# A change to a kernel

A Trainium2 kernel in raw Bass. Each change is traced through the code before it is run; then its result is given, and at the end why.

## The inputs

From the reference program:

~~~python
kernel_name = 'mk_gps_d1_gnn_r8_9b73bc'
~~~

The reference program's inputs, by name, type and shape:

~~~text
x: float32 [1250, 512]
src: int32 [21250]
dst: int32 [21250]
L0_gnn_gate_W: float32 [512, 4]
L0_gnn_gate_b: float32 [4]
L0_gnn_Wl: float32 [4, 2, 512, 512]
L0_gnn_bl: float32 [4, 2, 512]
L0_gnn_Wr: float32 [4, 2, 512, 512]
L0_mix_w_qkv: float32 [512, 1536]
L0_mix_w_out: float32 [512, 512]
L0_mix_b_out: float32 [512]
L0_ffn_gate_w: float32 [16, 512]
L0_ffn_expert_bias: float32 [16]
L0_ffn_shared_gate_up: float32 [1024, 512]
L0_ffn_shared_down: float32 [512, 512]
L0_ffn_expert_gate_up: float32 [16, 1024, 512]
L0_ffn_expert_down: float32 [16, 512, 512]
~~~

## The kernel

This version passes the check below. Parts that the changes do not touch are left out, as marked.

~~~python
import math
from contextlib import ExitStack
import concourse.bass as bass
from concourse import mybir
from concourse.alu_op_type import AluOpType as ALU
F32, F32R, BF16 = mybir.dt.float32, mybir.dt.float32r, mybir.dt.bfloat16
I16, I32, U32 = mybir.dt.int16, mybir.dt.int32, mybir.dt.uint32
ACT = mybir.ActivationFunctionType
AX = mybir.AxisListType
P = 128
N, D, E = 1250, 512, 21250
NT = math.ceil(N / P)
NP = NT * P
LAST = N - (NT - 1) * P
KD = D // P
CHUNKS = [(0, 428), (428, 426), (854, 426)]
EPS = 1e-5
ET = math.ceil(E / P)
# ... lines 19 to 21 left out
NW = NP // WIN
VISITS = 6
LONG = 3 * NW
ETP = ET + VISITS
# ... lines 26 to 33 left out
NE, TOPK, FF = 16, 3, 512
GU = 2 * FF
ROUTED = (TOPK * N + NE * P) // P
TILES = NT + ROUTED
ROW = 528
# ... lines 39 to 44 stand in the diff
    ctx = ExitStack()
    base = (nc.sbuf_base + 63) // 64 * 64
    def at(name, shape, dtype, offset):
        return nc.alloc_sbuf_tensor_at(name, shape, dtype, offset=base + offset)
    size = {F32: 4, F32R: 4, BF16: 2, I16: 2, I32: 4, U32: 4}
    place = [0]
    def here(name, shape, dtype):
        n = size[dtype]
        for s in shape[1:]:
            n *= s
        t = at(name, shape, dtype, place[0])
        place[0] += (n + 31) // 32 * 32
        assert base + place[0] <= nc.sbuf_usable_end, (name, place[0])
        return t
    ident = here("ident", [P, P], F32)
# ... lines 60 to 63 left out
    stats = here("stats", [P, NT, 6], F32)
    mv = here("mv", [P, NT, 2], F32)
    rstd = here("rstd", [P, 4, NT], F32)
# ... lines 67 to 80 stand in the diff
    W0 = place[0]
    WQKV = here("WQKV", [P, KD, 3 * D], F32)
    WO = at("WO", [P, KD, D], F32, W0)
# ... lines 84 to 86 left out
    bo = here("bo", [1, D], F32)
# ... lines 88 to 104 left out
    place[0] = R0
# ... lines 106 to 115 left out
    place[0] = R0
    GT = here("GT", [P, KD, NP], F32)
    XN_H = at("XN_H", [P, NT, D], F32R, place[0])
    HT = here("HT", [P, KD, NP], F32)
    place[0] += 512
    W4 = [here(f"W{n}", [P, KD, D], F32) for n in ("l1", "r1", "l2", "r2")]
# ... lines 122 to 131 stand in the diff
    xg = here("xg", [P, ROW], F32)
    xt = [here(f"xt{s}", [P, KD, P], F32R) for s in "HL"]
    ht = [here(f"ht{s}", [P, KD, P], F32R) for s in "HL"]
    sig = here("sig", [P, FF], F32)
    ug = here("ug", [P, FF], F32)
    hid = here("hid", [P, FF], F32)
    y = here("y", [P, D], F32)
    meta = here("meta", [P, 2, 2], F32)
    y_gate = here("y_gate", [P, 1], F32)
    y_tok = here("y_tok", [P, 1], U32)
    slot = here("slot", [P, 1], F32)
    gprod = here("gprod", [P, 4], F32)
# ... lines 144 to 150 stand in the diff
    fb = here("fb", [P, NE], F32)
    aff = here("aff", [P, NT, NE], F32)
    score = here("score", [P, NT, NE], F32)
# ... lines 154 to 156 left out
    io16 = here("io16", [P, NE], F32)
    pick = here("pick", [P, TOPK, NT, NE], F32)
    M = here("M", [P, NT + 1, NE], F32)
    pref = here("pref", [P, NT, NE], F32)
    tmp16 = here("tmp16", [P, NT, NE], F32)
    gsel = here("gsel", [P, TOPK, NT], F32)
    gsum = here("gsum", [P, 2, NT], F32)
    sl = here("sl", [P, TOPK, NT], F32)
    sl_u = here("sl_u", [P, TOPK, NT], U32)
    cnt = here("cnt", [P, 6, NE], F32)
# ... lines 167 to 173 stand in the diff
        return ctx.enter_context(nc.semaphore(name))
    ready = {n: sem(n) for n in (
        "x_in", "edge_fill", "edge_in", "wqkv_in", "small_in", "consts", "chain", "pool_chain",
# ... lines 177 to 179 left out
        "at_pe", "den_done", "at_done", "o_pe", "o_done", "mix_setup",
        "hot_ready", "lhot_ready", "long_pe", "long_done", "at_ready", "win_pe", "win_done",
# ... lines 182 to 188 stand in the diff
    )}
    w_in = [sem(f"w_in{i}") for i in range(4)]
    raw_in = [sem(f"raw_in{i}") for i in range(WB // RB)]
    S = ready
    block = ctx.enter_context(nc.Block())
    def cols(n):
        return slice(n * P, (n + 1) * P)
    def wait_first(eng, name, value):
        eng.wait_ge(S[name], value)
        eng.sem_inc(S["waited"], 1)
    def bank4(b):
        return B[b][:, :].rearrange("p (k n) -> p k n", k=KD)
    def experts(eng, tile):
        eng.wait_ge(S["f_nt"], 1)
        with eng.Fori(0, NE) as e:
            n = eng.value_load(nt_i[0:1, bass.ds(e, 1)], min_val=1, max_val=NT)
            tile(e, True)
            with eng.If(n > 1):
                with eng.Fori(1, n):
                    tile(e, False)
        n = eng.value_load(nt_i[0:1, NE:NE + 1], min_val=1, max_val=NT)
        with eng.Fori(0, n):
            tile(None, False)
    @block.sync
    def _(sp):
        sp.wait_ge(S["x_in"], 1)
        sp.dma_start(X[:, 0:NT - 1, :], x[0:(NT - 1) * P, :].rearrange("(t p) d -> p t d", p=P)).then_inc(S["x_in"], 16)
        sp.dma_start(X[0:LAST, NT - 1, :], x[(NT - 1) * P:N, :]).then_inc(S["x_in"], 16)
        sp.wait_ge(S["edge_fill"], 1)
        for k, t in enumerate((dst, src)):
            sp.dma_start(e_raw[:, 0, k, :], t[0:P * P].rearrange("(t p) -> t p", p=P)).then_inc(S["edge_in"], 16)
            sp.dma_start(e_raw[0:EFULL - P, 1, k, :],
                         t[P * P:EFULL * P].rearrange("(t p) -> t p", p=P)).then_inc(S["edge_in"], 16)
# ... lines 222 to 227 stand in the diff
        mats = [wl[:, 0], wr[:, 0], wl[:, 1], wr[:, 1]]
        sp.wait_ge(S["o_pe"], NT)
        with sp.Fori(0, GE) as e:
            for m, (freed, per) in enumerate((("h_pe", 12), ("h_pe", 12), ("g_pe", NT), ("e_pe", NT))):
                sp.wait_ge(S[freed], e * per + 1)
                sp.dma_start(W4[m][:, :, :], mats[m][bass.ds(e, 1)].rearrange("o (k p) n -> p (o k) n", p=P)).then_inc(w_in[m], 16)
            sp.dma_start(b2[:, :], bl[bass.ds(e, 1), 1, :]).then_inc(w_in[3], 16)
        sp.wait_ge(S["e_done"], GE * NT + 2)
        sp.wait_ge(S["conv_done"], (GE + 1) * NT + 2)
        for r in range(WB // RB):
            w = sh_gu[r * RB * P:(r + 1) * RB * P, :] if r < 2 else sh_dn
            sp.dma_start(raw[:, r * RB:(r + 1) * RB, :], w.rearrange("(q p) d -> p q d", p=P)).then_inc(raw_in[r], 16)
        sp.dma_start(fg_raw[:, :], ffn_gate).then_inc(S["f_small"], 16)
# ... lines 241 to 254 stand in the diff
                sp.wait_ge(S["prep_pe"], e * WB + (r + 1) * RB)
                w = ex_gu[bass.ds(e, 1), r * RB * P:(r + 1) * RB * P, :] if r < 2 else ex_dn[bass.ds(e, 1)]
                sp.dma_start(raw[:, r * RB:(r + 1) * RB, :], w.rearrange("o (q p) d -> p (o q) d", p=P)).then_inc(raw_in[r], 16)
    @block.gpsimd
    def _(pool):
        done = [0]
        def link(ins):
            done[0] += 1
            ins.then_inc(S["pool_chain"], 1)
            pool.wait_ge(S["pool_chain"], done[0])
        imprecise = dict(allow_small_or_imprecise_dtypes=True)
        link(pool.memset(X[96:P, NT - 1, :], 0.0))
        pool.sem_inc(S["x_in"], 1)
        pool.memset(e_raw[:, :, 0, :], N - 1)
        link(pool.memset(e_raw[:, :, 1, :], 8191))
        pool.sem_inc(S["edge_fill"], 1)
        link(pool.memset(ones_r[:, :].bitcast(F32), 1.0))
        link(pool.memset(ident[:, :], 0.0))
        link(pool.affine_select(out=ident[:, :], in_=ident[:, :], compare_op=ALU.not_equal, fill=1.0,
                                base=0, pattern=[[-1, P]], channel_multiplier=1))
        link(pool.memset(valid[:, :], 1.0))
        link(pool.affine_select(out=valid[:, :], in_=valid[:, :], compare_op=ALU.is_ge, fill=0.0,
                                base=N - 1, pattern=[[-P, NT]], channel_multiplier=-1))
        pool.iota(iota_key[:, :].rearrange("p (a w) -> p a w", a=NT), pattern=[[KEY, NT], [1, WIN]], base=0,
                  channel_multiplier=0, **imprecise)
        pool.iota(iota_low[:, :], pattern=[[1, P]], base=0, channel_multiplier=0, **imprecise)
        pool.iota(neg_win[:, :], pattern=[[-WIN, NW]], base=0, channel_multiplier=0, **imprecise)
        pool.iota(win[:, 0:1], pattern=[[0, 1]], base=0, channel_multiplier=WIN, **imprecise)
        pool.iota(win[:, 1:2], pattern=[[0, 1]], base=WIN, channel_multiplier=WIN, **imprecise)
        pool.iota(it_t[:, 0, :], pattern=[[1, ET]], base=1, channel_multiplier=0, **imprecise)
        pool.iota(it_t[:, 1, :], pattern=[[-1, ET]], base=256, channel_multiplier=0, **imprecise)
        pool.iota(io8[:, :], pattern=[[1, 8]], base=0, channel_multiplier=0, **imprecise)
# ... lines 287 to 289 left out
        pool.sem_inc(S["consts"], 1)
        for e in range(GE):
            pool.dma_start(b1_rows[e * KD:(e + 1) * KD, :],
                           bl[e, 0].rearrange("(k p) -> k p", p=P)).then_inc(S["small_in"], 16)
# ... lines 294 to 299 stand in the diff
        pool.wait_ge(S["bounds_out"], 1)
        for h in range(HP):
            last = pool.tensor_copy(V[:, :, h, P:P + 1], valid[:, :].unsqueeze(2))
        link(last)
        pool.sem_inc(S["mix_setup"], 1)
        for i in range(NT):
            pool.wait_ge(S["xn_h"], i + 1)
            pool.tensor_tensor(XN_L[:, i, :], XN[:, i, :], XN_H[:, i, :].bitcast(F32), ALU.subtract).then_inc(S["xn_l"], 1)
        pool.sem_inc(S["e_done"], 2)
        with pool.Fori(0, GE) as e:
            for i in range(NT):
                pool.wait_ge(S["e_gated"], e * NT + i + 3)
# ... lines 312 to 325 stand in the diff
        link(pool.memset(upper[:, :], 1.0))
        link(pool.affine_select(out=upper[:, :], in_=upper[:, :], compare_op=ALU.is_gt, fill=0.0,
                                base=0, pattern=[[1, P]], channel_multiplier=-1))
        pool.iota(meta[:, :, 1], pattern=[[0, 2]], base=DUMP, channel_multiplier=1, **imprecise)
        pool.memset(nt_i[:, 0:1], NT)
        link(pool.memset(meta[:, :, 0], 0.0))
# ... lines 332 to 351 stand in the diff
            add_rows(g)
            pool.reg_add(tile_no, tile_no, 1)
        def add_rows(g):
            wait_first(pool, "y_done", g + 2)
            pool.indirect_dma_start(
                out=out, out_offset=bass.IndirectOffsetOnAxis(ap=y_tok[:, 0:1], axis=0),
                in_=y[:, :], in_offset=None, compute_op=ALU.add).then_inc(S["y_added"], 16)
# ... lines 359 to 366 stand in the diff
        add_rows(pool.snap(tile_no, min_val=NT + NE, max_val=TILES))
    @block.scalar
    def _(act):
# ... lines 370 to 372 left out
        for i in range(NT):
            act.wait_ge(S["xt_pe"], i + 1)
            act.activation(XT[:, :, cols(i)], B[i % 2][:, :].rearrange("p (k n) -> p k n", k=KD),
                           ACT.Copy).then_inc(S["xt_done"], 1)
        act.wait_ge(S["ex_max"], 1)
        act.activation(lg[:, :, 0:GE], lg[:, :, 0:GE], ACT.Exp).then_inc(S["ex_exp"], 1)
        def window_pair(p):
            for w in (2 * p, 2 * p + 1):
                act.wait_ge(S["win_pe"], w + 1)
                act.activation(AT[:, :, w * WIN:(w + 1) * WIN],
                               B[6 + w % 2][:, 0:WC].rearrange("p (a w) -> p a w", a=NT), ACT.Copy).then_inc(S["win_done"], 1)
# ... lines 384 to 391 left out
        for i in range(NT):
# ... lines 393 to 399 left out
            act.activation(V[:, i, :, 0:P], B[4 + i % 2][:, :].rearrange("p (h m) -> p h m", h=HP),
                           ACT.Copy).then_inc(S["v_done"], 1)
            window_pair(PAIR_AFTER_KV[i])
        act.wait_ge(S["kv_pe"], HP)
        for n in range(12):
# ... lines 405 to 410 left out
            act.activation(expo[n % 2][:, 0:w], B[2 + n % 2][:, 0:w], ACT.Copy, bias=1e-6).then_inc(S["den_done"], 1)
            if n < NT:
                act.activation(XN_H[:, n, :], XN[:, n, :], ACT.Copy).then_inc(S["xn_h"], 1)
# ... lines 414 to 416 left out
        for i in range(2):
            act.activation(conv[i][:, :, :], AT[:, :, cols(i)], ACT.Copy).then_inc(S["conv_done"], 1)
        for i in range(NT):
# ... lines 420 to 422 left out
            act.activation(t1[i % 2][:, :], B[4 + i % 2][:, :], ACT.Copy, scale=inv_nat[:, i:i + 1]).then_inc(S["ag_scaled"], 1)
            act.activation(conv[i % 2][:, :, :], AT[:, :, cols((i + 2) % NT)], ACT.Copy).then_inc(S["conv_done"], 1)
        act.wait_ge(S["ag_tpe"], NT)
        act.sem_inc(S["h_done"], 2)
        act.wait_ge(S["small_in"], 16 * (GE + 3))
        with act.Fori(0, GE) as e:
            for n in range(12):
                (c, w), j = CHUNKS[n // KD], n % KD
                wait_first(act, "h_pe", e * 12 + n + 2)
                act.activation(HT[:, j, c:c + w], B[n % 2][:, 0:w], ACT.Relu,
                               bias=b1[:, bass.ds(e * KD + j, 1)]).then_inc(S["h_done"], 1)
            for i in range(NT):
                act.wait_ge(S["g_pe"], e * NT + i + 2)
                act.activation(GH[:, i, :], B[2 + i % 2][:, :], ACT.Copy).then_inc(S["g_h"], 1)
            for i in range(NT):
                act.wait_ge(S["e_pe"], e * NT + i + 2)
                act.wait_ge(S["e_done"], e * NT + i + 1)
                act.activation(t1[i % 2][:, :], B[4 + i % 2][:, :], ACT.Copy,
                               scale=inv_nat[:, i:i + 1]).then_inc(S["e_scaled"], 1)
                act.activation(conv[i % 2][:, :, :], AT[:, :, cols((i + 2) % NT)], ACT.Copy).then_inc(S["conv_done"], 1)
# ... lines 443 to 461 stand in the diff
        xt_high(1)
        act.sem_inc(S["y_done"], 1)
        tile_no = act.alloc_register("act_tile")
        act.reg_mov(tile_no, 0)
        def rows(g):
            act.wait_ge(S["dn_pe"], g + 1)
            act.wait_ge(S["meta_done"], g + 2)
            act.wait_ge(S["y_free"], g + 1)
            act.activation(y[:, :], B[5][:, :], ACT.Copy, scale=y_gate[:, 0:1]).then_inc(S["y_done"], 1)
# ... lines 471 to 496 stand in the diff
    @block.vector
    def _(dve):
        done = [0]
        def link(ins):
            done[0] += 1
            ins.then_inc(S["chain"], 1)
            dve.wait_ge(S["chain"], done[0])
        def normalise(dest, var_sem, std_sem, done_sem):
# ... lines 505 to 511 left out
            dve.sem_inc(S[var_sem], 1)
# ... lines 513 to 518 left out
            for i in range(NT):
                dve.tensor_scalar(dest[:, i, 0:D], X[:, i, :], mv[:, i, 0:1], rstd[:, 3, i:i + 1],
                                  ALU.subtract, ALU.mult).then_inc(S[done_sem], 1)
# ... lines 522 to 531 left out
        dve.sem_inc(S["edge_keys"], 1)
# ... lines 533 to 551 left out
        dve.sem_inc(S["edge_bounds"], 1)
        dve.wait_ge(S["edge_pe"], 2)
        link(dve.tensor_copy(row_f[:, :], B[4][0:1, 0:3 * NW]))
        link(dve.tensor_tensor(row_d[:, :], row_f[:, 2 * NW:3 * NW], row_f[:, NW:2 * NW], ALU.subtract))
        link(dve.tensor_copy(bounds_i[:, 0:LONG], row_f[:, :]))
        link(dve.tensor_reduce(bounds_i[:, LONG:LONG + 1], row_d[:, :], AX.X, ALU.max))
        dve.sem_inc(S["bounds_out"], 1)
# ... lines 559 to 562 left out
        link(dve.tensor_tensor(lg[:, :, 0:GE], B[6][:, 0:NT * GE].rearrange("p (t e) -> p t e", e=GE),
                               gb[:, :].unsqueeze(1).to_broadcast([P, NT, GE]), ALU.add))
        link(dve.tensor_reduce(lt[:, 0, :], lg[:, :, 0:GE], AX.X, ALU.max))
        link(dve.tensor_tensor(lg[:, :, 0:GE], lg[:, :, 0:GE], lt[:, 0, :].unsqueeze(2).to_broadcast([P, NT, GE]),
                               ALU.subtract))
        dve.sem_inc(S["ex_max"], 1)
# ... lines 569 to 571 left out
        link(dve.tensor_tensor(lg[:, :, 0:GE], lg[:, :, 0:GE], lt[:, 2, :].unsqueeze(2).to_broadcast([P, NT, GE]),
# ... lines 573 to 584 left out
        def feature(n, dest, e_tile, bank, exp_sem, done_sem):
            dve.wait_ge(S[exp_sem], n + 1)
            link(dve.tensor_scalar(e_tile, e_tile, 1.0, None, ALU.min))
            dve.scalar_tensor_tensor(dest, bank, 0.0, e_tile, op0=ALU.max, op1=ALU.add).then_inc(S[done_sem], 1)
# ... lines 589 to 592 left out
        def hot_pair(p):
            for w in (2 * p, 2 * p + 1):
                lo = dve.value_load(bounds_i[0:1, w:w + 1], min_val=0, max_val=ET - 1)
                if w >= 2:
                    dve.wait_ge(S["win_pe"], w - 1)
                for v in range(VISITS):
                    one_hots(w % 2, v, bass.ds(lo + v, 1), slice(w, w + 1)).then_inc(S["hot_ready"], 1)
# ... lines 600 to 608 left out
        for h in range(HP):
            dve.wait_ge(S["kv_pe"], h + 1)
            b = B[6 + h % 2]
            for r in (slice(0, 64), slice(64, P)):
                dve.tensor_copy(KVB[r, h, r], b[r, r])
                last = dve.tensor_copy(KSB[r, h, r], b[r, P:P + 1].to_broadcast([64, 64]))
# ... lines 615 to 628 left out
        with dve.If(long > 0):
            more = dve.alloc_register("dve_more")
            dve.reg_mov(more, 1)
            with dve.Fori(0, NW) as w:
                at = dve.value_load(bounds_i[0:1, bass.ds(w + NW, 1)], min_val=VISITS, max_val=ETP - 1)
                end = dve.value_load(bounds_i[0:1, bass.ds(w + 2 * NW, 1)], min_val=VISITS, max_val=ETP - 1)
                with dve.If(end > at):
                    with dve.Fori(at, end) as t:
                        m = dve.snap(more, min_val=1, max_val=NW * ET)
                        one_hots(0, 0, bass.ds(t, 1), bass.ds(w, 1)).then_inc(S["lhot_ready"], 1)
                        dve.wait_ge(S["long_pe"], m)
                        part = AT[:, :, bass.ds(w * WIN, WIN)]
# ... lines 641 to 644 left out
        dve.sem_inc(S["at_ready"], 1)
        def low_counts(n, i):
            with dve.If(long > 0):
                dve.wait_ge(S["conv_done"], n + 1)
                dve.wait_ge(S["ag_low_pe"], n + 1)
                dve.tensor_tensor(conv_low[:, :, :], AT[:, :, cols(i)], conv[i % 2][:, :, :].bitcast(F32), ALU.subtract)\
                    .then_inc(S["conv_l"], 1)
        for i in range(NT):
# ... lines 653 to 656 left out
            if i >= 1:
                dve.wait_ge(S["ag_tpe"], i)
                dve.tensor_copy(GT[:, :, cols(i - 1)], bank4((i - 1) % 2)).then_inc(S["ag_done"], 1)
        dve.wait_ge(S["ag_tpe"], NT)
        dve.tensor_copy(GT[:, :, cols(NT - 1)], bank4((NT - 1) % 2)).then_inc(S["ag_done"], 1)
        dve.sem_inc(S["g_done"], 2)
        dve.sem_inc(S["e_gated"], 2)
        with dve.Fori(0, GE) as e:
            for i in range(NT):
                dve.wait_ge(S["g_h"], e * NT + i + 1)
                dve.tensor_tensor(GL[:, i, :], B[2 + i % 2][:, :], GH[:, i, :].bitcast(F32), ALU.subtract).then_inc(S["g_done"], 1)
            for i in range(NT):
# ... lines 669 to 672 left out
                dve.tensor_scalar(t1[i % 2][:, :], t1[i % 2][:, :], 0.0,
                                  coef[:, i, bass.ds(e, 1)], ALU.max, ALU.mult).then_inc(S["e_gated"], 1)
# ... lines 675 to 682 stand in the diff
        for i in range(NT):
            last = dve.max(f8[:, i, :], score[:, i, :])
# ... lines 685 to 689 left out
        for k in range(TOPK):
            link(dve.tensor_tensor(pick[:, k, :, :], f8f[:, :, k:k + 1].to_broadcast([P, NT, NE]),
                                   io16[:, :].unsqueeze(1).to_broadcast([P, NT, NE]), ALU.is_equal))
            link(dve.tensor_tensor(tmp16[:, :, :], pick[:, k, :, :], aff[:, :, :], ALU.mult))
            link(dve.tensor_reduce(gsel[:, k, :], tmp16[:, :, :], AX.X, ALU.add))
        link(dve.tensor_tensor(gsum[:, 0, :], gsel[:, 0, :], gsel[:, 1, :], ALU.add))
# ... lines 696 to 701 stand in the diff
        link(dve.tensor_tensor(tmp16[:, :, :], tmp16[:, :, :], pick[:, 2, :, :], ALU.add))
        link(dve.tensor_tensor(M[:, 0:NT, :], tmp16[:, :, :], valid[:, :].unsqueeze(2).to_broadcast([P, NT, NE]), ALU.mult))
        link(dve.memset(pref[:, 0, :], 0.0))
        for i in range(1, NT):
            link(dve.tensor_tensor(pref[:, i, :], pref[:, i - 1, :], M[:, i - 1, :], ALU.add))
# ... lines 707 to 713 stand in the diff
        link(dve.tensor_copy(cnt[:, 1, :], cnt_i[:, :]))
        link(dve.tensor_scalar(cnt[:, 1, :], cnt[:, 1, :], 1.0, None, ALU.max))
        link(dve.tensor_copy(nt_i[:, 1:NE + 1], cnt[:, 1, :]))
        dve.sem_inc(S["f_nt"], 1)
        link(dve.memset(cnt[:, 2, :], 1.0))
# ... lines 719 to 725 stand in the diff
            link(dve.tensor_reduce(sl[:, k, :], tmp16[:, :, :], AX.X, ALU.add))
# ... lines 727 to 738 stand in the diff
        link(dve.memset(ht[1][:, :, :].bitcast(F32), 0.0))
        dve.sem_inc(S["ht_l"], 1)
        STEPS = 8
        def gates(n, c):
            def step(k, ins):
                ins.then_inc(S["t_chain"], 1)
                dve.wait_ge(S["t_chain"], c + k)
# ... lines 746 to 749 left out
            step(4, dve.tensor_copy(meta[:, 0, 1:2], xg[:, TCOL:TCOL + 1]))
# ... lines 751 to 754 left out
            dve.sem_inc(S["xg_read"], 1)
            dve.sem_inc(S["meta_done"], 1)
        dve.wait_ge(S["xt_h"], 1)
        low_part(xt[1][:, :, :], xt[0][:, :, :], bank4(2), "xt_l")
        gates(1, 0)
        tile_no = dve.alloc_register("dve_tile")
        dve.reg_mov(tile_no, 0)
# ... lines 762 to 790 stand in the diff
        dve.wait_ge(S["y_free"], g + 1)
        gates(g + 1, g * STEPS + STEPS - 1)
    @block.tensor
    def _(pe):
        def product(bank, pairs, start=True, stop=True):
            todo = []
            for a, b in pairs:
                if isinstance(a, tuple):
                    todo += [(a[0], b[0]), (a[0], b[1]), (a[1], b[0])]
                else:
                    todo.append((a, b))
            for n, (a, b) in enumerate(todo):
                last = pe.matmul(bank, a, b, start=start and n == 0, stop=stop and n == len(todo) - 1)
            return last
# ... lines 805 to 807 left out
        for g, n in ((0, P), (1, ET - P)):
            pe.transpose(T[:, g, 0, 0:n], e_f[0:n, g, 3, :], ident[0:n, 0:n])
            pe.transpose(T[:, g, 1, 0:n], e_f[0:n, g, 1, :], ident[0:n, 0:n])
            for k in range(2):
                c = k * ET + g * P
                last = pe.matmul(B[3][0:NW, c:c + n], e_mm[0:n, g, k:k + 1].to_broadcast([n, NW]), ident[0:n, 0:n],
                                 start=True, stop=True)
        last.then_inc(S["edge_pe"], 1)
        for i in range(NT):
# ... lines 817 to 819 left out
            for k in range(KD):
                last = pe.transpose(B[i % 2][:, cols(k)], XN[:, i, cols(k)], ident[:, :])
            last.then_inc(S["xt_pe"], 1)
        pe.wait_ge(S["edge_bounds"], 1)
        for k in range(3):
            last = pe.matmul(B[4][0:1, k * NW:(k + 1) * NW], lohi[:, 2 + k:3 + k], ident[0:NW, 0:NW], start=True, stop=True)
# ... lines 826 to 828 left out
        for i in range(NT):
            product(B[6][:, i * GE:(i + 1) * GE], [(XT[:, k, cols(i)], gw[:, k, :]) for k in range(KD)])\
                .then_inc(S["lg_pe"], 1)
        pe.transpose(B[7][:, 0:GE * KD], b1_rows[:, :], ident[0:GE * KD, 0:GE * KD]).then_inc(S["lg_pe"], 1)
# ... lines 833 to 842 left out
        for n in range(12):
# ... lines 844 to 846 left out
            product(B[n % 2][:, 0:w], [(WQKV[:, k, cols(j)], XT[:, k, c:c + w]) for k in range(KD)])\
# ... lines 848 to 853 left out
        for i in range(NT):
            if i >= 2:
                pe.wait_ge(S["k_done"], i - 1)
            product(B[2 + i % 2][:, :], [(XT[:, k, cols(i)], WQKV[:, k, D:2 * D]) for k in range(KD)])\
# ... lines 858 to 860 left out
            product(B[4 + i % 2][:, :], [(XT[:, k, cols(i)], WQKV[:, k, 2 * D:3 * D]) for k in range(KD)])\
# ... lines 862 to 873 left out
        for n in range(12):
# ... lines 875 to 878 left out
            product(B[2 + n % 2][:, 0:w], [(KSB[:, h, :], QT[:, h, c:c + w])]).then_inc(S["at_pe"], 1)
# ... lines 880 to 889 left out
        with pe.If(long > 0):
            more = pe.alloc_register("pe_more")
            pe.reg_mov(more, 1)
            with pe.Fori(0, NW) as w:
                at = pe.value_load(bounds_i[0:1, bass.ds(w + NW, 1)], min_val=VISITS, max_val=ETP - 1)
# ... lines 895 to 901 left out
        def aggregate(n, i, bank, high, low, ones=None):
            def products(counts, parts, a, stop):
                for part in parts:
                    last = pe.matmul(bank, counts[:, a, :], part[:, a, :], start=False if started else True,
                                     stop=stop and part is parts[-1], skip_group_check=True)
# ... lines 907 to 912 left out
            with pe.If(long > 0):
# ... lines 914 to 916 left out
                if ones is None:
                    last.then_inc(S["ag_low_pe"], 1)
            if ones is not None:
# ... lines 920 to 927 left out
        def transpose_rows_out(i):
# ... lines 929 to 931 left out
            for k in range(KD):
                last = pe.transpose(B[i % 2][:, cols(k)], t1[i % 2][:, cols(k)], ident[:, :])
            last.then_inc(S["ag_tpe"], 1)
        pe.wait_ge(S["xn_l"], NT)
        pe.sem_inc(S["ag_low_pe"], 1)
        for i in range(NT):
# ... lines 938 to 941 left out
            aggregate(i, i, B[4 + i % 2][:, :], XN_H, XN_L, ones=B[2 + i % 2][:, 0:2]).then_inc(S["ag_pe"], 1)
# ... lines 943 to 946 left out
        pe.sem_inc(S["h_pe"], 1)
        pe.sem_inc(S["g_pe"], 1)
        pe.sem_inc(S["e_pe"], 1)
        with pe.Fori(0, GE) as e:
            for m in range(2):
                pe.wait_ge(w_in[m], e * 16 + 16)
            for n in range(12):
                (c, w), j = CHUNKS[n // KD], n % KD
                pe.wait_ge(S["h_done"], e * 12 + n + 1)
                product(B[n % 2][:, 0:w], [(W4[0][:, k, cols(j)], GT[:, k, c:c + w]) for k in range(KD)]
                        + [(W4[1][:, k, cols(j)], XT[:, k, c:c + w]) for k in range(KD)]).then_inc(S["h_pe"], 1)
            pe.wait_ge(S["h_done"], e * 12 + 14)
            pe.wait_ge(w_in[2], e * 16 + 16)
            for i in range(NT):
                pe.wait_ge(S["g_done"], e * NT + i + 1)
                product(B[2 + i % 2][:, :], [(HT[:, k, cols(i)], W4[2][:, k, :]) for k in range(KD)])\
# ... lines 963 to 965 left out
            for i in range(NT):
                pe.wait_ge(S["e_gated"], e * NT + i + 1)
                product(B[6 + i % 2][:, :], [(HT[:, k, cols(i)], W4[3][:, k, :]) for k in range(KD)]
                        + [(ones_row[:, :], b2[:, :])])
                aggregate(e * NT + (i + NT), i, B[4 + i % 2][:, :], GH, GL).then_inc(S["e_pe"], 1)
        pe.wait_ge(S["e_gated"], GE * NT + 2)
        pe.wait_ge(S["f_small"], 32)
        for k in range(KD):
            last = pe.transpose(B[2][:, k * NE:(k + 1) * NE], fg_raw[:, cols(k)], ident[0:NE, 0:NE])
# ... lines 975 to 1003 stand in the diff
                last = pe.transpose(B[2][:, cols(k)], xg[:, cols(k)], ident[:, :])
            last.then_inc(S["xt_tpe"], 1)
        transpose_rows(1)
        tile_no = pe.alloc_register("pe_tile")
# ... lines 1008 to 1055 stand in the diff
        down(pe.snap(tile_no, min_val=NT + NE, max_val=TILES))
    ctx.close()
_INS = ["x", "src", "dst", "L0_gnn_gate_W", "L0_gnn_gate_b", "L0_gnn_Wl", "L0_gnn_bl", "L0_gnn_Wr",
        "L0_mix_w_qkv", "L0_mix_w_out", "L0_mix_b_out", "L0_ffn_gate_w", "L0_ffn_expert_bias",
        "L0_ffn_shared_gate_up", "L0_ffn_shared_down", "L0_ffn_expert_gate_up", "L0_ffn_expert_down"]
def kernel(**inputs):
# ... lines 1062 to 1070 left out
    args.append(nc.dram_tensor("out_rows", (N + P, D), F32, kind="ExternalOutput").ap())
# ... lines 1072 to 1074 left out
~~~

## The check

Each version is built for the chip and then run in the instruction-level simulator with its race detector on. The run must end, and the outputs must be finite and agree with the reference within bounds. A version can fail by a data race, a semaphore race, a deadlock, NaN or inf, wrong values, a read of memory that it has not written, or a refusal by the build. The simulator fills memory that was never written with NaN and refuses most reads of bytes that still belong to an earlier tile.

## Change 1, to the kernel above

~~~diff
--- before.py
+++ after.py
@@ -39,6 +39,7 @@
 GCOL, SCOL, TCOL = D, D + 4, D + 8
 WB = GU // P + D // P
 RB = 4
+PREP_BANKS = (4, 6, 7)
 DUMP = N
 def program(nc, x, src, dst, gate_w, gate_b, wl, bl, wr, w_qkv, w_out, b_out, ffn_gate, ffn_bias,
             sh_gu, sh_dn, ex_gu, ex_dn, out):
@@ -67,14 +68,14 @@
     b1 = here("b1", [P, GE * KD], F32)
     bounds_i = here("bounds_i", [1, 3 * NW + 1], I32)
     ones_r = here("ones_r", [P, 2], F32R)
-    assert place[0] <= 4096
-    place[0] = 4096
+    fill = here("fill", [P, ROW], F32)
+    place[0] = X0 = (place[0] + 255) // 256 * 256
     X = here("X", [P, NT, D], F32)
     XN = here("XN", [P, NT, D], F32)
     XT = here("XT", [P, KD, NP], F32)
     AT = here("AT", [P, NT, NP], I16)
     R0 = place[0]
-    XN_L = at("XN_L", [P, NT, D], F32R, 4096 + NT * D * 4)
+    XN_L = at("XN_L", [P, NT, D], F32R, X0 + NT * D * 4)
     K = here("K", [P, NT, D], F32)
     V = here("V", [P, NT, HP, VW], F32)
     QT = here("QT", [P, KD, NP], F32)
@@ -122,10 +123,10 @@
     b2 = here("b2", [1, D], F32)
     t1 = [here(f"t1_{i}", [P, D], F32) for i in range(2)]
     GH = here("GH", [P, NT, D], F32R)
-    GL = at("GL", [P, NT, D], F32R, 4096 + NT * D * 4)
+    GL = at("GL", [P, NT, D], F32R, X0 + NT * D * 4)
     conv = [here(f"conv{i}", [P, NT, P], F32R) for i in range(2)]
     conv_low = here("conv_low", [P, NT, P], F32R)
-    place[0] = 4096 + NT * D * 4
+    place[0] = X0 + NT * D * 4
     GUW = [here(f"GUW{s}", [P, 2, KD, GU], F32R) for s in "HL"]
     DNW = [here(f"DNW{s}", [P, 2, KD, D], F32R) for s in "HL"]
     raw = here("raw", [P, WB, D], F32)
@@ -144,7 +145,6 @@
     nt_i = here("nt_i", [P, NE + 1], I32)
     F0 = place[0]
     XR = here("XR", [P, NT, ROW], F32)
-    fill = here("fill", [P, ROW], F32)
     xft = [here(f"xft{i}", [P, KD, P], F32) for i in range(2)]
     fg_raw = here("fg_raw", [NE, D], F32)
     fgT = here("fgT", [P, KD, NE], F32)
@@ -167,7 +167,6 @@
     cnt_i = here("cnt_i", [P, NE], I32)
     upper = here("upper", [P, P], F32)
     ones2 = here("ones2", [P, P], F32)
-    zero_row = here("zero_row", [P, D], F32)
     B = [ctx.enter_context(nc.psum_tensor(f"B{i}", [P, 512], F32)) for i in range(8)]
     slots = nc.dram_tensor("slots", [(TILES + 1) * P, ROW], F32, kind="Internal").ap()
     def sem(name):
@@ -182,7 +181,7 @@
         "xn_h", "xn_l", "conv_done", "conv_l", "ag_low_pe", "ag_pe", "ag_inv", "ag_scaled", "ag_tpe", "ag_done",
         "h_pe", "h_done", "g_pe", "g_h", "g_done", "e_pe", "e_scaled", "e_gated", "e_done", "e_chain",
         "f_var", "f_std", "f_xn", "f_tpe", "f_tdone", "f_lg", "f_aff", "f_sel", "f_rank", "f_slots",
-        "f_consts", "f_filled", "f_small", "f_placed", "f_shared", "f_base", "fgt_pe", "fgt_done",
+        "fill_made", "f_consts", "f_filled", "f_small", "f_placed", "f_shared", "f_base", "fgt_pe", "fgt_done",
         "prep_pe", "prep_h", "prep_l", "xg_in", "xt_tpe", "xt_h", "xt_l", "gate_pe", "up_pe",
         "sig_done", "hid_done", "h_tpe", "ht_h", "ht_l", "dn_pe", "y_done", "y_added", "y_free", "meta_done",
         "t_chain", "xg_read", "f_nt", "waited",
@@ -222,6 +221,13 @@
             sp.dma_start(e_raw[EFULL - P:EFULL - P + 1, 1, k, 0:ETAIL],
                          t[EFULL * P:E].rearrange("(t p) -> t p", t=1)).then_inc(S["edge_in"], 16)
         sp.dma_start(WQKV[:, :, :], w_qkv.rearrange("(k p) n -> p k n", p=P)).then_inc(S["wqkv_in"], 16)
+        sp.wait_ge(S["fill_made"], 1)
+        sp.dma_start(out[DUMP:DUMP + P, :], fill[:, 0:D]).then_inc(S["f_filled"], 16)
+        per = 8
+        for t in range(NT, TILES + 1, per):
+            n = min(per, TILES + 1 - t)
+            sp.dma_start(slots[t * P:(t + n) * P, :].rearrange("(t p) c -> p t c", p=P),
+                         fill[:, :].unsqueeze(1).to_broadcast([P, n, ROW])).then_inc(S["f_filled"], 16)
         sp.wait_ge(S["k_pe"], NT)
         sp.wait_ge(S["v_pe"], NT)
         sp.dma_start(WO[:, :, :], w_out.rearrange("(k p) n -> p k n", p=P)).then_inc(S["wqkv_in"], 16)
@@ -241,14 +247,8 @@
         sp.dma_start(fb[:, :], ffn_bias.partition_broadcast(P)).then_inc(S["f_small"], 16)
         sp.dma_start(out[0:(NT - 1) * P, :].rearrange("(t p) d -> p t d", p=P), X[:, 0:NT - 1, :]).then_inc(S["f_filled"], 16)
         sp.dma_start(out[(NT - 1) * P:N, :], X[0:LAST, NT - 1, :]).then_inc(S["f_filled"], 16)
+        sp.wait_ge(S["f_xn"], NT)
         sp.wait_ge(S["f_consts"], 1)
-        sp.dma_start(out[DUMP:DUMP + P, :], zero_row[:, :]).then_inc(S["f_filled"], 16)
-        per = 8
-        for t in range(NT, TILES + 1, per):
-            n = min(per, TILES + 1 - t)
-            sp.dma_start(slots[t * P:(t + n) * P, :].rearrange("(t p) c -> p t c", p=P),
-                         fill[:, :].unsqueeze(1).to_broadcast([P, n, ROW])).then_inc(S["f_filled"], 16)
-        sp.wait_ge(S["f_slots"], 1)
         sp.dma_start(slots[0:NP, :].rearrange("(t p) c -> p t c", p=P), XR[:, :, :]).then_inc(S["f_shared"], 16)
         with sp.Fori(0, NE) as e:
             for r in range(WB // RB):
@@ -294,6 +294,9 @@
         pool.dma_start(gw[:, :, :], gate_w.rearrange("(k p) n -> p k n", p=P)).then_inc(S["small_in"], 16)
         pool.dma_start(gb[:, :], gate_b.partition_broadcast(P)).then_inc(S["small_in"], 16)
         pool.dma_start(bo[:, :], b_out.rearrange("(o d) -> o d", o=1)).then_inc(S["small_in"], 16)
+        link(pool.memset(fill[:, :], 0.0))
+        link(pool.iota(fill[:, TCOL:TCOL + 1], pattern=[[0, 1]], base=DUMP, channel_multiplier=1, **imprecise))
+        pool.sem_inc(S["fill_made"], 1)
         pool.memset(lg[:, :, :], -1.0)
         pool.memset(KVB[:, :, :], 0.0)
         link(pool.memset(KSB[:, :, :], 0.0))
@@ -312,14 +315,11 @@
                 pool.tensor_tensor(X[:, i, :], X[:, i, :], t1[i % 2][:, :], ALU.add).then_inc(S["e_done"], 1)
         pool.wait_ge(S["e_done"], GE * NT + 2)
         pool.wait_ge(S["conv_done"], (GE + 1) * NT + 2)
-        link(pool.memset(zero_row[:, :], 0.0))
-        link(pool.memset(fill[:, :], 0.0))
-        link(pool.iota(fill[:, TCOL:TCOL + 1], pattern=[[0, 1]], base=DUMP, channel_multiplier=1, **imprecise))
-        pool.sem_inc(S["f_consts"], 1)
         link(pool.memset(XR[:, :, D:ROW], 0.0))
         pool.memset(XR[:, :, GCOL + TOPK:GCOL + TOPK + 1], 1.0)
         pool.iota(XR[:, :, SCOL + TOPK], pattern=[[P, NT]], base=0, channel_multiplier=1, **imprecise)
-        pool.iota(XR[:, :, TCOL], pattern=[[P, NT]], base=0, channel_multiplier=1, **imprecise)
+        link(pool.iota(XR[:, :, TCOL], pattern=[[P, NT]], base=0, channel_multiplier=1, **imprecise))
+        pool.sem_inc(S["f_consts"], 1)
         pool.iota(io16[:, :], pattern=[[1, NE]], base=0, channel_multiplier=0, **imprecise)
         pool.iota(slot[:, :], pattern=[[0, 1]], base=0, channel_multiplier=1, **imprecise)
         pool.memset(ones2[:, :], 1.0)
@@ -332,20 +332,21 @@
         pool.sem_inc(S["f_consts"], 1)
         fills = 3 + math.ceil((TILES + 1 - NT) / 8)
         pool.wait_ge(S["f_filled"], 16 * fills)
-        pool.wait_ge(S["f_slots"], 1)
-        for i in range(NT):
-            r = P if i < NT - 1 else LAST
-            for k in range(TOPK):
-                pool.indirect_dma_start(
-                    out=slots, out_offset=bass.IndirectOffsetOnAxis(ap=sl_u[0:r, k, i:i + 1], axis=0),
-                    in_=XR[0:r, i, :], in_offset=None).then_inc(S["f_placed"], 16)
-        pool.wait_ge(S["f_placed"], 16 * NT * TOPK)
         pool.wait_ge(S["f_shared"], 16)
         tile_no = pool.alloc_register("pool_tile")
         pool.dma_start(xg[:, :], slots[0:P, :]).then_inc(S["xg_in"], 16)
         pool.reg_mov(tile_no, 0)
-        def tile():
+        def tile(scatter=None):
             g = pool.snap(tile_no, min_val=0, max_val=TILES - 1)
+            if scatter is not None:
+                for i in scatter:
+                    r = P if i < NT - 1 else LAST
+                    for k in range(TOPK):
+                        pool.indirect_dma_start(
+                            out=slots, out_offset=bass.IndirectOffsetOnAxis(ap=sl_u[0:r, k, i:i + 1], axis=0),
+                            in_=XR[0:r, i, :], in_offset=None).then_inc(S["f_placed"], 16)
+                if NT - 1 in scatter:
+                    pool.wait_ge(S["f_placed"], 16 * NT * TOPK)
             pool.wait_ge(S["xt_tpe"], g + 1)
             pool.wait_ge(S["xg_read"], g + 1)
             pool.dma_start(xg[:, :], slots[bass.ds(g * P + P, P), :]).then_inc(S["xg_in"], 16)
@@ -359,8 +360,10 @@
             pool.wait_ge(S["y_added"], g * 16 + 16)
             pool.sem_inc(S["y_free"], 1)
         pool.sem_inc(S["y_free"], 1)
-        pool.wait_ge(S["f_nt"], 1)
-        with pool.Fori(0, NE + 1) as e:
+        pool.wait_ge(S["f_slots"], 1)
+        for i in range(NT):
+            tile([i])
+        with pool.Fori(1, NE + 1) as e:
             n = pool.value_load(nt_i[0:1, bass.ds(e, 1)], min_val=1, max_val=NT)
             with pool.Fori(0, n):
                 tile()
@@ -443,19 +446,16 @@
         act.wait_ge(S["f_var"], 1)
         act.activation(rstd[:, 1, :], rstd[:, 0, :], ACT.Sqrt).then_inc(S["f_std"], 1)
         act.preload_act_table(ACT.Sigmoid)
-        for i in range(NT):
-            act.wait_ge(S["f_tpe"], i + 1)
-            act.activation(xft[i % 2][:, :, :], B[i % 2][:, :].rearrange("p (k n) -> p k n", k=KD),
-                           ACT.Copy).then_inc(S["f_tdone"], 1)
+        for q in range(WB):
+            act.wait_ge(S["prep_pe"], q + 1)
+            dest = GUW[0][:, 0, :, cols(q)] if q < GU // P else DNW[0][:, 0, :, cols(q - GU // P)]
+            act.activation(dest, bank4(PREP_BANKS[q % 3]), ACT.Copy).then_inc(S["prep_h"], 1)
+            if 1 <= q <= NT:
+                act.wait_ge(S["f_tpe"], q)
+                act.activation(xft[(q - 1) % 2][:, :, :], bank4((q - 1) % 2), ACT.Copy).then_inc(S["f_tdone"], 1)
         act.wait_ge(S["f_lg"], NT)
         act.activation(aff[:, :, :], B[3][:, 0:NT * NE].rearrange("p (t e) -> p t e", e=NE),
                        ACT.Sigmoid).then_inc(S["f_aff"], 1)
-        def prep_h(n, q, par):
-            act.wait_ge(S["prep_pe"], n + 1)
-            dest = GUW[0][:, par, :, cols(q)] if q < GU // P else DNW[0][:, par, :, cols(q - GU // P)]
-            act.activation(dest, bank4(6 + q % 2), ACT.Copy).then_inc(S["prep_h"], 1)
-        for q in range(WB):
-            prep_h(q, q, 0)
         def xt_high(n):
             act.wait_ge(S["xt_tpe"], n)
             act.activation(xt[0][:, :, :], bank4(2), ACT.Copy).then_inc(S["xt_h"], 1)
@@ -471,26 +471,25 @@
         def tile(e, first):
             g = act.snap(tile_no, min_val=0, max_val=TILES - 1)
             par = None if e is None else (e + 1) & 1
-            def blocks(lo):
-                if first:
-                    for q in range(lo, lo + 3):
-                        wait_first(act, "prep_pe", e * WB + (WB + q + 1))
-                        if q < GU // P:
-                            dest = GUW[0][:, bass.ds(par, 1), :, cols(q)]
-                        else:
-                            dest = DNW[0][:, bass.ds(par, 1), :, cols(q - GU // P)]
-                        act.activation(dest.rearrange("p o k n -> p (o k) n"), bank4(6 + q % 2),
-                                       ACT.Copy).then_inc(S["prep_h"], 1)
+            def blocks(*qs):
+                for q in qs if first else ():
+                    wait_first(act, "prep_pe", e * WB + (WB + q + 1))
+                    if q < GU // P:
+                        dest = GUW[0][:, bass.ds(par, 1), :, cols(q)]
+                    else:
+                        dest = DNW[0][:, bass.ds(par, 1), :, cols(q - GU // P)]
+                    act.activation(dest.rearrange("p o k n -> p (o k) n"), bank4(PREP_BANKS[q % 3]),
+                                   ACT.Copy).then_inc(S["prep_h"], 1)
+            blocks(0, 1, 2)
             act.wait_ge(S["gate_pe"], g + 1)
             act.activation(sig[:, :], B[0][:, :], ACT.Sigmoid).then_inc(S["sig_done"], 1)
-            blocks(0)
-            blocks(3)
+            blocks(3, 4, 5, 6, 7)
             xt_high(g + 2)
             rows(g)
-            blocks(6)
+            blocks(8)
             act.wait_ge(S["h_tpe"], g + 1)
             act.activation(ht[0][:, :, :], bank4(3), ACT.Copy).then_inc(S["ht_h"], 1)
-            blocks(9)
+            blocks(9, 10, 11)
             act.reg_add(tile_no, tile_no, 1)
         experts(act, tile)
         rows(act.snap(tile_no, min_val=NT + NE, max_val=TILES))
@@ -675,8 +674,14 @@
         dve.wait_ge(S["e_done"], GE * NT + 2)
         dve.wait_ge(S["f_consts"], 2)
         normalise(XR, "f_var", "f_std", "f_xn")
+        def low_part(dest_l, dest_h, bank, done_sem):
+            return dve.tensor_tensor(dest_l, bank, dest_h.bitcast(F32), ALU.subtract).then_inc(S[done_sem], 1)
         dve.wait_ge(S["fgt_pe"], 1)
         dve.tensor_copy(fgT[:, :, :], B[2][:, 0:KD * NE].rearrange("p (k e) -> p k e", e=NE)).then_inc(S["fgt_done"], 1)
+        for q in range(WB):
+            dve.wait_ge(S["prep_h"], q + 1)
+            pair = [w[:, 0, :, cols(q)] for w in GUW] if q < GU // P else [w[:, 0, :, cols(q - GU // P)] for w in DNW]
+            low_part(pair[1], pair[0], bank4(PREP_BANKS[q % 3]), "prep_l")
         dve.wait_ge(S["f_small"], 32)
         dve.wait_ge(S["f_aff"], 1)
         link(dve.tensor_tensor(score[:, :, :], aff[:, :, :], fb[:, :].unsqueeze(1).to_broadcast([P, NT, NE]), ALU.add))
@@ -696,6 +701,7 @@
         link(dve.tensor_tensor(gsum[:, 0, :], gsum[:, 0, :], gsel[:, 2, :], ALU.add))
         link(dve.tensor_scalar(gsum[:, 0, :], gsum[:, 0, :], 1e-9, None, ALU.add))
         link(dve.reciprocal(gsum[:, 1, :], gsum[:, 0, :]))
+        dve.wait_ge(S["f_shared"], 16)
         for k in range(TOPK):
             link(dve.tensor_tensor(XR[:, :, GCOL + k], gsel[:, k, :], gsum[:, 1, :], ALU.mult))
         link(dve.tensor_tensor(tmp16[:, :, :], pick[:, 0, :, :], pick[:, 1, :, :], ALU.add))
@@ -707,7 +713,7 @@
         link(dve.tensor_tensor(M[:, NT, :], pref[:, NT - 1, :], M[:, NT - 1, :], ALU.add))
         dve.sem_inc(S["f_sel"], 1)
         dve.wait_ge(S["f_rank"], 1)
-        counts = B[4][:, NT * NE:(NT + 1) * NE]
+        counts = B[5][:, NT * NE:(NT + 1) * NE]
         link(dve.tensor_scalar(cnt[:, 0, :], counts, float(P - 1), None, ALU.add))
         link(dve.tensor_copy(cnt_i[:, :], cnt[:, 0, :]))
         link(dve.tensor_scalar(cnt_i[:, :], cnt_i[:, :], 7, None, ALU.logical_shift_right))
@@ -719,7 +725,7 @@
         link(dve.tensor_tensor_scan(cnt[:, 3, :], cnt[:, 2, :], cnt[:, 1, :], float(NT), ALU.mult, ALU.add))
         link(dve.tensor_tensor(cnt[:, 4, :], cnt[:, 3, :], cnt[:, 1, :], ALU.subtract))
         link(dve.tensor_scalar(cnt[:, 4, :], cnt[:, 4, :], float(P), None, ALU.mult))
-        ranks = B[4][:, 0:NT * NE].rearrange("p (t e) -> p t e", e=NE)
+        ranks = B[5][:, 0:NT * NE].rearrange("p (t e) -> p t e", e=NE)
         link(dve.tensor_tensor(score[:, :, :], ranks, cnt[:, 4, :].unsqueeze(1).to_broadcast([P, NT, NE]), ALU.add))
         for k in range(TOPK):
             link(dve.tensor_tensor(tmp16[:, :, :], score[:, :, :], pick[:, k, :, :], ALU.mult))
@@ -727,12 +733,6 @@
             link(dve.tensor_copy(XR[:, :, SCOL + k], sl[:, k, :]))
         link(dve.tensor_copy(sl_u[:, :, :], sl[:, :, :]))
         dve.sem_inc(S["f_slots"], 1)
-        def low_part(dest_l, dest_h, bank, done_sem):
-            return dve.tensor_tensor(dest_l, bank, dest_h.bitcast(F32), ALU.subtract).then_inc(S[done_sem], 1)
-        for q in range(WB):
-            dve.wait_ge(S["prep_h"], q + 1)
-            pair = [w[:, 0, :, cols(q)] for w in GUW] if q < GU // P else [w[:, 0, :, cols(q - GU // P)] for w in DNW]
-            low_part(pair[1], pair[0], bank4(6 + q % 2), "prep_l")
         for w in DNW:
             link(dve.memset(w[:, 1, :, :].bitcast(F32), 0.0))
         link(dve.memset(ht[0][:, :, :].bitcast(F32), 0.0))
@@ -762,29 +762,29 @@
         def tile(e, first):
             g = dve.snap(tile_no, min_val=0, max_val=TILES - 1)
             par = None if e is None else (e + 1) & 1
-            def blocks(lo):
-                if first:
-                    for q in range(lo, lo + 3):
-                        dve.wait_ge(S["prep_h"], e * WB + (WB + q + 1))
-                        ws, qq = (GUW, q) if q < GU // P else (DNW, q - GU // P)
-                        pair = [w[:, bass.ds(par, 1), :, cols(qq)].rearrange("p o k n -> p (o k) n") for w in ws]
-                        low_part(pair[1], pair[0], bank4(6 + q % 2), "prep_l")
+            def blocks(*qs):
+                for q in qs if first else ():
+                    dve.wait_ge(S["prep_h"], e * WB + (WB + q + 1))
+                    ws, qq = (GUW, q) if q < GU // P else (DNW, q - GU // P)
+                    pair = [w[:, bass.ds(par, 1), :, cols(qq)].rearrange("p o k n -> p (o k) n") for w in ws]
+                    low_part(pair[1], pair[0], bank4(PREP_BANKS[q % 3]), "prep_l")
+            blocks(0, 1, 2)
             dve.wait_ge(S["sig_done"], g + 1)
             dve.tensor_tensor(ug[:, :], sig[:, :], B[0][:, :], ALU.mult).then_inc(S["t_chain"], 1)
-            blocks(0)
-            dve.wait_ge(S["t_chain"], g * STEPS + (STEPS))
+            blocks(3, 4, 5, 6)
+            dve.wait_ge(S["t_chain"], g * STEPS + STEPS)
             dve.wait_ge(S["up_pe"], g + 1)
             dve.tensor_tensor(hid[:, :], ug[:, :], B[1][:, :], ALU.mult).then_inc(S["hid_done"], 1)
-            blocks(3)
+            blocks(7)
+            dve.wait_ge(S["xt_h"], g + 2)
+            low_part(xt[1][:, :, :], xt[0][:, :, :], bank4(2), "xt_l")
             dve.wait_ge(S["y_free"], g + 1)
             dve.wait_ge(S["y_done"], g + 1)
             gates(g + 2, g * STEPS + STEPS)
-            dve.wait_ge(S["xt_h"], g + 2)
-            low_part(xt[1][:, :, :], xt[0][:, :, :], bank4(2), "xt_l")
-            blocks(6)
+            blocks(8)
             dve.wait_ge(S["ht_h"], g + 1)
             low_part(ht[1][:, :, :], ht[0][:, :, :], bank4(3), "ht_l")
-            blocks(9)
+            blocks(9, 10, 11)
             dve.reg_add(tile_no, tile_no, 1)
         experts(dve, tile)
         g = dve.snap(tile_no, min_val=NT + NE, max_val=TILES)
@@ -975,29 +975,30 @@
         last.then_inc(S["fgt_pe"], 1)
         pe.wait_ge(S["f_xn"], NT)
         pe.wait_ge(S["fgt_done"], 1)
-        for i in range(NT):
-            if i >= 2:
-                pe.wait_ge(S["f_lg"], i - 1)
+        def weight_block(q):
             for k in range(KD):
-                last = pe.transpose(B[i % 2][:, cols(k)], XR[:, i, cols(k)], ident[:, :])
-            last.then_inc(S["f_tpe"], 1)
+                last = pe.transpose(B[PREP_BANKS[q % 3]][:, cols(k)], raw[:, q, cols(k)], ident[:, :])
+            last.then_inc(S["prep_pe"], 1)
+        def logits(i):
             pe.wait_ge(S["f_tdone"], i + 1)
             product(B[3][:, i * NE:(i + 1) * NE], [(xft[i % 2][:, k, :], fgT[:, k, :]) for k in range(KD)])\
                 .then_inc(S["f_lg"], 1)
-        def weight_block(q):
-            for k in range(KD):
-                last = pe.transpose(B[6 + q % 2][:, cols(k)], raw[:, q, cols(k)], ident[:, :])
-            last.then_inc(S["prep_pe"], 1)
-        pe.wait_ge(S["f_sel"], 1)
-        for i in range(NT):
-            product(B[4][:, i * NE:(i + 1) * NE], [(upper[:, :], M[:, i, :]), (ones2[:, :], pref[:, i, :])])
-        product(B[4][:, NT * NE:(NT + 1) * NE], [(ones2[:, :], M[:, NT, :])]).then_inc(S["f_rank"], 1)
         for q in range(WB):
             if q % RB == 0:
                 pe.wait_ge(raw_in[q // RB], 16)
-            if q >= 2:
-                pe.wait_ge(S["prep_l"], q - 1)
+            if q >= 3:
+                pe.wait_ge(S["prep_l"], q - 2)
             weight_block(q)
+            if q < NT:
+                for k in range(KD):
+                    last = pe.transpose(B[q % 2][:, cols(k)], XR[:, q, cols(k)], ident[:, :])
+                last.then_inc(S["f_tpe"], 1)
+            if 1 <= q <= NT:
+                logits(q - 1)
+        pe.wait_ge(S["f_sel"], 1)
+        for i in range(NT):
+            product(B[5][:, i * NE:(i + 1) * NE], [(upper[:, :], M[:, i, :]), (ones2[:, :], pref[:, i, :])])
+        product(B[5][:, NT * NE:(NT + 1) * NE], [(ones2[:, :], M[:, NT, :])]).then_inc(S["f_rank"], 1)
         def transpose_rows(n):
             pe.wait_ge(S["xg_in"], n * 16)
             for k in range(KD):
@@ -1008,48 +1009,46 @@
         pe.reg_mov(tile_no, 0)
         previous = pe.alloc_register("pe_previous")
         pe.reg_mov(previous, 1)
-        def down(g):
+        def split_product(bank, rows, weights, after):
+            for k in range(KD):
+                for n, (a, b) in enumerate(((0, 0), (0, 1), (1, 0))):
+                    last = pe.matmul(bank, rows[a][:, k, :], weights[b](k), start=k == 0 and n == 0,
+                                     stop=k == KD - 1 and n == 2)
+                if k < KD - 1:
+                    after(k)
+            return last
+        def down(g, after=lambda k: None):
             pe.wait_ge(S["ht_l"], g + 1)
             pe.wait_ge(S["y_done"], g + 1)
             par = pe.snap(previous, min_val=0, max_val=1)
-            for k in range(KD):
-                for n, (a, b) in enumerate(((0, 0), (0, 1), (1, 0))):
-                    last = pe.matmul(B[5][:, :], ht[a][:, k, :],
-                                     DNW[b][:, bass.ds(par, 1), k, :].rearrange("p o n -> p (o n)"),
-                                     start=k == 0 and n == 0, stop=k == KD - 1 and n == 2)
-            last.then_inc(S["dn_pe"], 1)
+            split_product(B[5][:, :], ht, [lambda k, w=w: w[:, bass.ds(par, 1), k, :].rearrange("p o n -> p (o n)")
+                                           for w in DNW], after).then_inc(S["dn_pe"], 1)
+            after(KD - 1)
         def tile(e, first):
             g = pe.snap(tile_no, min_val=0, max_val=TILES - 1)
             ee = NE if e is None else e
             par = ee & 1
-            def blocks(lo):
+            def block(q):
                 if first:
-                    for q in range(lo, lo + 3):
-                        if q % RB == 0:
-                            pe.wait_ge(raw_in[q // RB], e * 16 + 32)
-                        pe.wait_ge(S["prep_l"], e * WB + (WB + q - 1))
-                        weight_block(q)
+                    if q % RB == 0:
+                        pe.wait_ge(raw_in[q // RB], e * 16 + 32)
+                    pe.wait_ge(S["prep_l"], e * WB + (WB + q - 2))
+                    weight_block(q)
             pe.wait_ge(S["xt_l"], g + 1)
             for half, done in ((0, "gate_pe"), (1, "up_pe")):
-                for k in range(KD):
-                    for n, (a, b) in enumerate(((0, 0), (0, 1), (1, 0))):
-                        last = pe.matmul(B[half][:, :], xt[a][:, k, :],
-                                         GUW[b][:, bass.ds(par, 1), k, half * FF:(half + 1) * FF]
-                                         .rearrange("p o n -> p (o n)"),
-                                         start=k == 0 and n == 0, stop=k == KD - 1 and n == 2)
-                last.then_inc(S[done], 1)
-                if half == 0:
-                    blocks(0)
-            blocks(3)
+                split_product(B[half][:, :], xt,
+                              [lambda k, w=w: w[:, bass.ds(par, 1), k, half * FF:(half + 1) * FF]
+                               .rearrange("p o n -> p (o n)") for w in GUW],
+                              lambda k: block(half * KD + k)).then_inc(S[done], 1)
+                block(half * KD + KD - 1)
             transpose_rows(g + 2)
-            down(g)
+            down(g, lambda k: block(2 * KD + k) if k < KD - 1 else None)
             pe.reg_mov(previous, par)
-            blocks(6)
             pe.wait_ge(S["hid_done"], g + 1)
             for k in range(KD):
                 last = pe.transpose(B[3][:, cols(k)], hid[:, cols(k)], ident[:, :])
             last.then_inc(S["h_tpe"], 1)
-            blocks(9)
+            block(WB - 1)
             pe.reg_add(tile_no, tile_no, 1)
         pe.wait_ge(S["prep_l"], WB)
         experts(pe, tile)
~~~

### Trace

1. Hunks in order.
 - `PREP_BANKS = (4, 6, 7)` is added.
 - `fill` moves to the fixed area. X0 is computed instead of the constant 4096, and XN_L, GL and the FFN base follow it.
 - `zero_row` is dropped and semaphore `fill_made` is added.
 - SP writes the dump rows and the slot fills early. The copy of XR to `slots[0:NP]` now waits for `f_xn` and `f_consts` instead of `f_slots`.
 - Pool makes `fill` early, its first `f_consts` increment moves, and the scatters move into the shared tiles.
 - ACT, DVE and PE run the first weight preparation together with the logits, over three banks. Ranks move from B[4] to B[5].
 - Inside `tile`, weight blocks are spread between the k steps of the products.

2. Space. `fill` takes 528*4 = 2112 bytes. The old area was at most 4096, so X0 is at most 6400 after rounding to 256. GNN phase: X, XN and XT are 20480 each and AT is 25600, so R0 = X0 + 87040. Then GT 20480, HT 20480, the gap 512, W4 32768, b2 2048, t1 4096, GH 20480, conv 10240 and conv_low 5120 add 116224. The end is X0 + 203264, at most 209664. About 208 KiB = 212992 is usable by the Trainium skill's SBUF page, so at least 3328 bytes remain, less any nonzero `nc.sbuf_base`, which is not printed. The FFN phase ends near X0 + 196500. The mixing phase has left-out allocations, so its total cannot be formed; it grows by at most 2304 bytes.

3. Early fill. Pool runs `link(pool.memset(fill...))`, `link(pool.iota(fill[:, TCOL:TCOL + 1]...))`, then `sem_inc(fill_made)`; SP waits for 1. The dump source `fill[:, 0:D]` excludes TCOL = 520, so it is zero. `fill` now lies below X0, so no later phase tensor covers it. Count for `f_filled`: one dump DMA, the fill DMAs and two X DMAs match `fills = 3 + ...`. Only the full total is waited for, so the early increments do not mislead. Nothing Pool does before this depends on SP passing that wait, in the printed lines.

4. Shared copy. Is XR complete when SP reads it at `f_xn` NT and `f_consts` 1? DVE wrote columns 0:D. Pool wrote D:ROW, with the memset linked and the last iota linked before the increment. The two unlinked Pool writes between them precede that iota in each core's FIFO, and completion requires all eight cores. GCOL and SCOL 0 to 2 are still zero in this copy. For slot 0 a zero SCOL could match, but its gate is 0 and column TOPK holds gate 1.0, so the shared gate (formula partly left out) is not disturbed. Does DVE overwrite XR under the DMA? `dve.wait_ge(S["f_shared"], 16)` stands before the first GCOL write, and the SCOL writes are later. SP reaches the copy without any DVE step beyond `f_xn`, so there is no cycle.

5. Scatter. Pool waits for `f_slots` before `tile([0])`. Trip i issues three scatters, then loads tile g+1. Trips 0 to 8 load slots rows below NP = 1280, while the scan starts at NT, so scatter rows are at least 1280. Trip 9 waits `f_placed` 16*10*3 = 480 before loading row block 10, the first routed one. The removed `f_nt` wait is covered: DVE increments `f_nt` before `f_slots`. Group 0 is ten static tiles and groups 1 to 16 come from `Fori(1, NE + 1)`, matching `nt_i[0] = NT` used by the others.

6. Setup pipeline on PE. Block q uses bank q%3 and waits `prep_l` q-2, which is block q-3. First trips q = 0, 1, 2 need no wait: banks 4, 6 and 7 were drained before `e_gated` and `f_xn`. XR transpose q goes to B[q%2]. Iteration q-1 ran `logits(q-2)`, which waited `f_tdone` q-1, so tile q-2 had left that bank. At q = 10 only `logits(9)` remains; q = 11 has neither.

7. The `f_lg` self-wait was removed. Can ACT overwrite `xft[(q-1)%2]` while `logits(q-3)` reads it? ACT waits `f_tpe` q, the transpose issued at iteration q-1. `logits(q-3)` was issued at iteration q-2. The Trainium skill's TensorE page says matmuls start and complete in program order, so the read is over.

8. Setup deadlock. At iteration q PE waits `f_tdone` q. ACT gives it after `prep_pe` q+1 and `f_tpe` q, both already issued. DVE needs only `fgt_pe` and then `prep_h` in order. The loops advance together. GUW and DNW overlay XN, XT, AT, GT and HT, but raw arrives only after `e_done` and `conv_done`, so those are dead.

9. Ranks in B[5]. `down(0)` also writes B[5]. It waits `ht_l` 1, which DVE increments after `f_slots`, after its last read of `ranks`. Both `counts` and `ranks` moved, as did all the products.

10. Steady tile, PE order: gate with blocks 0, 1, 2, then `gate_pe`, 3; up with 4, 5, 6, then `up_pe`, 7; row transposes; down with 8, 9, 10, then `dn_pe`; hid transposes; 11. The bank guard is `e * WB + (WB + q - 2)`. For q = 0 it demands block 9 of the previous expert, and 12 is a multiple of 3, so bank 4 agrees. Block transposes write banks 4, 6, 7 while open sums live in 0, 1, 5; zero regions are per bank, so no partial sum loses its bits.

11. Deadlock in that tile. Block 3 needs low 0; ACT and DVE do 0 to 2 before waiting for gate or sig. Block 6 needs low 3, which DVE does after sig and before `up_pe`. Block 7 needs low 4; blocks 8, 9, 10 need low 5, 6, 7. ACT finishes 3 to 7 before `xt_high` and `rows`; DVE does 7 after `hid`, which needs `up_pe` and, through `t_chain`, `ug`. Thus `dn_pe` does not need block 8. Block 11 needs low 8: ACT does it after `rows(g)`, DVE after `gates`. `rows` needs `meta_done` g+2, which needs `xt_h` from ACT's earlier step. No cycle.

12. Does the down product read weights being replaced? On the first tile of expert e, `previous` is (e-1)&1, the same half as par = (e+1)&1. Blocks 8 to 10 are transposed during the down product, but only into PSUM. ACT writes DNW[0] in `blocks(8)`, after `rows(g)` waited `dn_pe` g+1; DVE writes the low part only after `prep_h`. The old reader is finished. GUW's half was last read by gate and up of the earlier tile, before `prep_pe` in PE order.

13. Moved DVE `gates`. It now follows the `xt_h` wait and keeps `y_free` and `y_done`. The `t_chain` numbers are unchanged: `ug` makes 8, and then gates starts from g*8+8. The next gate product still waits `xt_l`, which follows DVE's reads of B[0] and B[1].

14. Forecast: no fault was found. The riskiest access is the overwrite of the DNW half while the late down product uses it; it closes at `act.wait_ge(S["dn_pe"], g + 1)` in `rows` ahead of `blocks(8)`. What remains open is the mixing phase's space, and the left-out part of `gates`. A pass is expected.

Verdict before the run: it passes the check (chance of passing: 84 in 100).

### Result

The version passed the check.

## Why change 1 passed

A near version failed with a data race:

~~~text
RaceCondition: Single-core race (core 0)
WRITE(DNWH_120) without proper synchronization with prior op READ(DNWH_120) which is PE instruction #2685, but this WRITE is only synchronized with PE instructions through #2682.
Prior Instruction I-8532 :  PE Matmult out=[dt.float32@B5_set:[[512, 128], [1, 512]]] in=[dt.float32r@DNWH_120_set:R[PE_tmp_8526][[4096, 128], [1, 512]], dt.float32r@htL_127_set+128:[[512, 128], [1, 128]]] start_tensor_calc=False stop_tensor_calc=False tile_size=(128, 128) tile_position=(0, 0) 
[cut]
~~~

From that version to this one:

~~~diff
--- before.py
+++ after.py
@@ -486,9 +486,9 @@
             blocks(3, 4, 5, 6, 7)
             xt_high(g + 2)
-            blocks(8, 9, 10)
             rows(g)
-            blocks(11)
+            blocks(8)
             act.wait_ge(S["h_tpe"], g + 1)
             act.activation(ht[0][:, :, :], bank4(3), ACT.Copy).then_inc(S["ht_h"], 1)
+            blocks(9, 10, 11)
             act.reg_add(tile_no, tile_no, 1)
         experts(act, tile)
@@ -782,7 +782,8 @@
             dve.wait_ge(S["y_done"], g + 1)
             gates(g + 2, g * STEPS + STEPS)
-            blocks(8, 9, 10, 11)
+            blocks(8)
             dve.wait_ge(S["ht_h"], g + 1)
             low_part(ht[1][:, :, :], ht[0][:, :, :], bank4(3), "ht_l")
+            blocks(9, 10, 11)
             dve.reg_add(tile_no, tile_no, 1)
         experts(dve, tile)
@@ -1042,5 +1043,5 @@
                 block(half * KD + KD - 1)
             transpose_rows(g + 2)
-            down(g, lambda k: block(2 * KD + k))
+            down(g, lambda k: block(2 * KD + k) if k < KD - 1 else None)
             pe.reg_mov(previous, par)
             pe.wait_ge(S["hid_done"], g + 1)
@@ -1048,4 +1049,5 @@
                 last = pe.transpose(B[3][:, cols(k)], hid[:, cols(k)], ident[:, :])
             last.then_inc(S["h_tpe"], 1)
+            block(WB - 1)
             pe.reg_add(tile_no, tile_no, 1)
         pe.wait_ge(S["prep_l"], WB)
~~~

The weakest place is the half of `DNW` being refilled. On an expert's first tile, `down(g)` reads half `previous` = (e-1)&1, and ACT refills half `par = (e + 1) & 1`, the same one. Block 8 is the first to write `DNW`, since `GU // P` is 8. Its `prep_pe` comes from a transpose placed after down's k = 0 products, so that semaphore says nothing about k = 1, 2, 3. The line that keeps it right is `act.wait_ge(S["dn_pe"], g + 1)` in `rows(g)`, now ahead of `blocks(8)`.

The near version ran `blocks(8, 9, 10)` before `rows(g)`. Its message shows a write to `DNWH_120` ordered after PE only through #2682, while Matmult #2685 still reads it into `B5_set`. The operand `htL_127_set+128` is `ht[1]` at k = 1, the third product of that step. So #2682 is likely block 8's last transpose and the writer likely ACT's q = 8 activation; the writer's line is cut. DVE's writes to the low half follow `prep_h`, hence ACT.

The rule comes from the code and the message: a semaphore covers the increments' instruction and what PE issued before it, not later readers.

The trace in hindsight. The forecast was right. Step 12 decided it: it found that the two halves coincide and closed the write at `rows` before `blocks(8)`, the order the near version lacked.

One number is false. Step 2: "The FFN phase ends near X0 + 196500"; the printed tensors alone reach X0 + 196896, before the left-out ones. That still lies below the GNN phase's X0 + 203264, whose sum recounts correctly. Other recounts hold: nine DMAs for `fills`, 480 for `f_placed`, and the block 0 guard reaching the previous expert's block 9.

Steps 2 and 4 touched left-out allocations and gate lines, and step 14 kept the mixing-phase space and `gates` open. The pass settles both for the check; nothing here ran on a chip.

To carry over. When the refill of a double buffer is interleaved into the product that last reads the half, check that each writer is ordered after that product's final increment, by its own wait or through another engine's; the increment of a transpose placed midway through it does not cover the remaining reads.
